# Context unpooling, masked cross-attention and two quantised feed-forward layers

A Trainium2 kernel in raw Bass, and a series of changes to it. Each change is traced through the code, then its result is given.

The kernel is written with one program per engine and explicit semaphores; `Signal` counts a producer's increments, and `wait` adds `turn * per` so that one count works in every trip of a `Fori` loop. After a setup phase, a first loop over `BLOCKS` blocks of four tiles applies the first layer to `X`, then `attention` runs either `tail_plan` or `all_plan`, and two last loops apply the convolutional feed-forward layer and store the result. TensorE writes the eight PSUM banks, ScalarE and VectorE empty them into one SBUF arena, GpSimd does powers, gathers and the bf16 splitting of the queries, and the sync and scalar engines load the inputs. In attention, each bank use that the plan lists in `p.uses` ends with `p.take`, which increments that bank's free semaphore, and `p.before` or `p.taken` waits for it. A five-engine `barrier` stands before attention and another after it.

## The inputs

The reference program's inputs, by name, type and shape:

~~~text
x: float32 [1, 2048, 256]
ctx_2048: float32 [1, 1601, 512]
mask_BxS2_if0: int32 [1, 1601]
mask_BxS2_ik0: int32 [1, 1601]
L0_xattn_W_in: float32 [256, 256]
L0_xattn_b_in: float32 [256]
L0_xattn_g_res: float32 [256]
L0_xattn_g_init: float32 [512]
L0_ffn_ln1_g: float32 [256]
L0_ffn_ln1_b: float32 [256]
L0_ffn_w1: float32 [1024, 256]
L0_ffn_b1: float32 [1024]
L0_ffn_ln2_g: float32 [1024]
L0_ffn_ln2_b: float32 [1024]
L0_ffn_w2: float32 [256, 1024]
L0_ffn_b2: float32 [256]
L1_xattn_b: float32 [1]
L1_ffn_w1: float32 [1024, 256]
L1_ffn_conv_w: float32 [1024, 1, 3]
L1_ffn_conv_b: float32 [1024]
L1_ffn_w2: float32 [256, 1024]
~~~

## The kernel

This version passes the check below. Parts that the changes do not touch are left out, as marked.

~~~python
from contextlib import ExitStack
import numpy as np
import concourse.bass as bass
from concourse import mybir
P = 128
ALU = mybir.AluOpType
ACT = mybir.ActivationFunctionType
AX = mybir.AxisListType
F32 = mybir.dt.float32
BF16 = mybir.dt.bfloat16
F16 = mybir.dt.float16
I32 = mybir.dt.int32
EPS = 1e-5
CLIP = 1e-5
QMAX = 127.0
ROUND = 12582912.0
MASK_STEP = 1e30
MASK_PAD = -300000000
LOWEST = -3.0e38
LOGP = -1e-3
LEN_MAX = 4096.0
HEADS = 8
LIVE_TAIL = 4
# ... lines 24 to 32 left out
    def __init__(self, sem, name, per):
        self.sem, self.name, self.per, self.seen = sem, name, per, 0
    def inc(self, instruction):
        self.seen += 1
        instruction.then_inc(self.sem, 1)
        return self.seen
    def wait(self, engine, n, turn=0):
        engine.wait_ge(self.sem, turn * self.per + n)
def build(nc, T, out_d, debug=None):
    x_d, ctx_d = T["x"], T["ctx_2048"]
    S, D = x_d.shape[1], x_d.shape[2]
    KEYS, DC = ctx_d.shape[1], ctx_d.shape[2]
    H = T["L0_ffn_w1"].shape[0]
    DH = D // HEADS
    TILES, BT = S // P, 4
    BLOCKS, BW = TILES // BT, BT * P
    KT = (KEYS + P - 1) // P
    KLAST = KEYS - (KT - 1) * P
    DK, HK = D // P, H // P
    TAIL = KT - LIVE_TAIL
    scratch = nc.dram_tensor("depooled_scratch", (KT * P, D), F32, kind="Internal").ap()
    held = ExitStack()
    with held:
        WORDS = 53000
        arena = held.enter_context(nc.sbuf_tensor("arena", [P, WORDS], F32))
        at = [0]
        peak = [0]
        def sb(*shape, dt=F32):
            n = int(np.prod(shape))
            size = {F32: 4, I32: 4, BF16: 2, F16: 2}[dt]
            words = (n * size + 31) // 32 * 8
            a = arena[:, at[0]:at[0] + words]
            at[0] += words
            peak[0] = max(peak[0], at[0])
            assert at[0] <= WORDS, at
            if dt is not F32:
                a = a.bitcast(dt)
            a = a[:, 0:n]
            if len(shape) == 2:
                return a.rearrange("p (a b) -> p a b", a=shape[0])
            if len(shape) == 3:
                return a.rearrange("p (a b c) -> p a b c", a=shape[0], b=shape[1])
            return a
        banks = held.enter_context(nc.psum_tensor("banks", [P, 8, 512], F32))
        def bank(i, n=1):
            return banks[:, i, :] if n == 1 else banks[:, i:i + n, :]
        def bank16(i):
            return banks[:, i, :].bitcast(BF16)
        X = sb(TILES, D)
        CTX = sb(KT, DC)
# ... lines 83 to 108 left out
        G = sb(TILES, D)
# ... lines 110 to 130 left out
        U = sb(KT, D)
# ... lines 132 to 136 left out
        F = {}
# ... lines 138 to 157 left out
        F["q2"] = sb(2, H, dt=BF16)
        F["gT"] = sb(2, HK, P, dt=BF16)
        first_end = at[0]
        def attention_memory(nkt):
            at[0] = mark_whole
            A = {"bn": sb(BT, 6), "mv": sb(BT, 2)}
            A["v"], A["r"], A["rq"] = sb(BT), sb(BT), sb(BT)
            A["q"] = sb(BT, D)
            A["q1"] = sb(BT, D)
            A["rowA"] = sb(BT * HEADS, 4, DH, dt=BF16)
            A["rowB"] = sb(BT * HEADS, 4, DH, dt=BF16)
            A["high"], A["mid"], A["low"] = (sb(BT, D, dt=BF16) for _ in range(3))
            A["K"] = sb(HEADS * 2, nkt * P, dt=BF16)
            A["QA"] = sb(HEADS, BW, dt=BF16)
            A["QB"] = sb(HEADS, BW, dt=BF16)
            A["E"] = sb(2, 4 * BW)
            A["junk"] = sb(2, 512)
            nch = (nkt + 3) // 4
            A["mx"] = sb(HEADS, BT, nch)
            A["m"] = sb(HEADS, BT)
            A["nm"], A["n1"], A["n2"] = sb(HEADS, BT), sb(HEADS, BT), sb(HEADS, BT)
            A["rsum"] = sb(512)
            A["att"] = sb(512)
            return A
        A_tail = attention_memory(LIVE_TAIL)
        A_all = attention_memory(KT)
        attention_end = at[0]
        NB = 2 * P
        at[0] = mark_whole
        L = {"bn": sb(BT, 6), "mv": sb(BT, 2)}
        L["v"], L["r"], L["am"], L["amc"], L["rc"], L["sc"], L["dq"] = (sb(BT) for _ in range(7))
        L["z"], L["t"] = sb(BT, D), sb(BT, D)
        L["q"] = sb(BT, D, dt=BF16)
        L["qT"] = sb(DK, S + 2, dt=BF16)
        L["undo"] = sb(1, S + 2)
        L["hh"] = sb(2, 2, NB + 2)
        L["c0"] = sb(2, 2, NB)
        L["c1"] = sb(2, 2, NB)
        L["c2"] = sb(2, 2, NB)
        L["s"] = sb(2, 2, NB)
        L["sm"] = sb(2, 8)
        L["t2"] = sb(2, H)
        L["q2"] = sb(2, H, dt=BF16)
        L["gT"] = sb(2, HK, P, dt=BF16)
        sigs = {}
        semaphores = {}
        def sig(name, per=0, path=""):
            if path + name not in sigs:
                if name not in semaphores:
                    semaphores[name] = held.enter_context(nc.semaphore(name))
                sigs[path + name] = Signal(semaphores[name], name, per)
            return sigs[path + name]
        def dma_sem(name):
            return held.enter_context(nc.semaphore(name))
        ld = {n: dma_sem("ld_" + n) for n in
              ("consts", "x", "ctx", "lens", "w", "win", "bias", "mcol", "mrow", "conv", "vec")}
        gathered, stored, sc_stored = dma_sem("gathered"), dma_sem("stored"), dma_sem("scratch_stored")
        for n, per in dict(ident16=1, memsets=7).items():
            sig(n, per)
        PER1 = dict(f_bn=BT, f_mv=BT, f_v=1, f_r=1, f_z=BT, f_zps=DK, f_zT=DK, f_xg=2, f_proj=1, f_x1=1,
                    f_bn1=BT, f_mv1=BT, f_v1=1, f_r1=1, f_ha=BT, f_h=BT, f_small=4, f_t=BT, f_q=1,
                    f_qps=1, f_qT=1, f_x1b=1, f_up=BT, f_hp=BT, f_g=BT, f_bn2=2 * BT, f_mv2=BT, f_v2=BT,
                    f_r2=BT, f_ua=BT, f_u=BT, f_small2=4 * BT, f_t2=BT, f_q2=BT, f_q2ps=BT, f_gT=BT,
# ... lines 221 to 223 left out
        barrier_sem = held.enter_context(nc.semaphore("barrier"))
        barriers = {}
        def barrier(eng):
            n = barriers[eng.engine] = barriers.get(eng.engine, 0) + 1
            eng.drain().then_inc(barrier_sem, 1)
            eng.wait_ge(barrier_sem, 5 * n)
        class Plan:
            def __init__(self, tag, kt0, nkt, A):
# ... lines 232 to 256 left out
                for f, c in zip(self.free, count):
                    f.per = c
            def taken(self, eng, key, turn=None):
                b, n = self.uses[key]
                f = self.free[b - 4]
                if turn is None:
                    f.wait(eng, n)
                else:
                    f.wait(eng, self.base[b - 4] + n, turn)
            def before(self, eng, key, turn=None):
                b, n = self.uses[key]
                f = self.free[b - 4]
                if turn is None:
                    if n > 1:
                        f.wait(eng, n - 1)
                else:
                    f.wait(eng, self.base[b - 4] + n - 1, turn)
            def take(self, key, instruction):
                instruction.then_inc(self.free[self.uses[key][0] - 4].sem, 1)
            def signal(self, name, per=0):
                return sig("x_" + name, per, path=self.tag)
            def keys(self, c):
                a, b = self.chunks[c]
                return a * P, min(b * P, KEYS - self.n0)
        def plan_signals(p):
            nch, steps = len(p.chunks), 4 * p.nkt
            for n, per in dict(bn=BT, mv=BT, v=1, r=1, rq=1, q=BT, parts=4, laid=5, qaps=4, rs=HEADS * BT * nch, mx=2,
                               shift=2 * 5, qbps=4, st=steps, exp=steps, pv=2 * p.nkt, rc=2, att=2, atps=2,
                               kparts=0, kps=0).items():
                p.signal(n, per)
        tail_plan = Plan("t_", TAIL, LIVE_TAIL, A_tail)
        all_plan = Plan("a_", 0, KT, A_all)
        for p in (tail_plan, all_plan):
            plan_signals(p)
        PER3 = dict(l_bn=BT, l_mv=BT, l_v=1, l_r=1, l_z=BT, l_small=5, l_t=BT, l_q=1, l_qps=1, l_ups=1, l_qT=1, l_un=1)
        PER4 = dict(m_h=4, m_hh=4, m_c0=8, m_c1=8, m_c2=8, m_s=4, m_row=4, m_small=10, m_t2=2, m_q2=2, m_q2ps=2,
                    m_gT=2, m_down=2, m_x=2)
        for n, per in {**PER3, **PER4}.items():
            sig(n, per)
        def attention_pool(pool, p):
            A = p.A
            ip = p.signal("init")
            ip.inc(nc.gpsimd.memset(A["rowB"][:, :, 3, :], 1.0))
            p.signal("kps").wait(pool, len(p.keygroups) * HEADS)
            ip.inc(nc.gpsimd.memset(A["rowB"][:, :, 3, :], 0.0))
            ip.wait(pool, 2)
            with pool.Fori(0, BLOCKS) as blk:
                p.signal("v").wait(pool, 1, blk)
                p.signal("r").inc(nc.gpsimd.tensor_tensor(A["r"], A["v"], halfpow[:, 0:BT], ALU.pow))
                p.signal("q").wait(pool, BT, blk)
                c = p.signal("parts")
                settled(pool, "Pool")
                c.inc(nc.gpsimd.tensor_copy(A["high"], A["q"]))
                c.wait(pool, 1, blk)
                c.inc(nc.gpsimd.tensor_tensor(A["q1"], A["q"], A["high"], ALU.subtract))
                c.wait(pool, 2, blk)
                settled(pool, "Pool")
                c.inc(nc.gpsimd.tensor_copy(A["mid"], A["q1"]))
                c.wait(pool, 3, blk)
                c.inc(nc.gpsimd.tensor_tensor(A["low"], A["q1"], A["mid"], ALU.subtract))
                p.taken(pool, ("qb", 3), blk)
        def attention_act(act, p):
            A = p.A
            for g, (k0, k1) in enumerate(p.keygroups):
                w = (k1 - k0) * P
                for h in range(HEADS):
                    n = g * HEADS + h + 1
                    p.signal("kps").wait(act, n)
                    src = bank16(p.uses["k", g, h][0])[:, 0:2 * w].rearrange("p (s n) -> p s n", s=2)
                    p.take(("k", g, h), nc.scalar.activation(A["K"][:, 2 * h:2 * h + 2, k0 * P:k1 * P], src, ACT.Copy))
            with act.Fori(0, BLOCKS) as blk:
                def spill(kind, f, dst):
                    key = (kind, f)
                    p.signal(kind + "ps").wait(act, f + 1, blk)
                    p.take(key, nc.scalar.activation(dst[:, 2 * f:2 * f + 2, :], bank16(p.uses[key][0]).rearrange("p (s n) -> p s n", s=2), ACT.Copy))
                def exps(hg):
                    for kt in range(p.nkt):
# ... lines 334 to 350 left out
        def attention_dve(dve, p):
            A, V = p.A, nc.vector
# ... lines 353 to 355 left out
            def lay(c, row, parts, src, n):
                w = len(range(*parts.indices(4)))
                piece = src[:, 0:n, :].rearrange("p t (h d) -> p (t h) d", d=DH)
                if w == 1:
                    c.inc(V.tensor_copy(row[:, 0:n * HEADS, parts.start, :], piece))
                else:
                    c.inc(V.tensor_copy(row[:, 0:n * HEADS, parts, :], piece.unsqueeze(2).broadcast_to([P, n * HEADS, w, DH])))
# ... lines 363 to 382 left out
            with dve.Fori(0, BLOCKS) as blk:
# ... lines 384 to 386 left out
                p.signal("bn").wait(dve, BT, blk)
                settled(dve)
                for j in range(BT):
                    p.signal("mv").inc(V.bn_aggr(A["mv"][:, j, :], A["bn"][:, j, :]))
# ... lines 391 to 395 left out
                for j in range(BT):
                    p.signal("q").inc(V.tensor_scalar(A["q"][:, j:j + 1, :], X[:, bass.ds(t0 + j, 1), :], A["mv"][:, j, 0:1], A["rq"][:, j:j + 1], ALU.subtract, ALU.mult))
                p.signal("parts").wait(dve, 4, blk)
                c = p.signal("laid")
                lay(c, A["rowA"], slice(0, 4, 2), A["high"], BT)
                lay(c, A["rowA"], slice(1, 4, 2), A["mid"], BT)
                lay(c, A["rowB"], slice(0, 1), A["low"], BT)
                lay(c, A["rowB"], slice(1, 2), A["high"], BT)
                lay(c, A["rowB"], slice(2, 3), A["mid"], BT)
                def row_max(h):
                    for j in range(BT):
                        for c in range(nch):
                            key = ("rs", h, j, c)
                            a, b = p.keys(c)
                            p.signal("rs").wait(dve, (h * BT + j) * nch + c + 1, blk)
                            settled(dve)
                            p.take(key, V.tensor_tensor_reduce(A["junk"][:, p.uses[key][0] - 4, 0:b - a], bank(p.uses[key][0])[:, 0:b - a], maskrow[:, p.n0 + a:p.n0 + b],
                                                               1.0, LOWEST, ALU.add, ALU.max, A["mx"][:, h, j, c:c + 1]))
                def shift(hg):
                    h0 = hg * 4
                    hs = slice(h0, h0 + 4)
                    for b in (4, 5):
                        key = [k for k in p.order if k[0] == "rs" and k[1] < h0 + 4 and p.uses[k][0] == b][-1]
                        p.taken(dve, key, blk)
                    p.signal("mx").inc(V.tensor_reduce(A["m"][:, hs, :], A["mx"][:, hs, :, :], AX.X, ALU.max))
                    p.signal("mx").wait(dve, hg + 1, blk)
                    c, n = p.signal("shift"), 5 * hg
                    part = [A["rowB"].rearrange("p (j h) f w -> p h j f w", j=BT)[:, hs, :, 3, i] for i in range(3)]
                    c.inc(V.tensor_scalar(A["nm"][:, hs, :], A["m"][:, hs, :], -1.0, None, ALU.mult))
                    c.wait(dve, n + 1, blk)
                    c.inc(V.tensor_copy(part[0], A["nm"][:, hs, :]))
                    c.wait(dve, n + 2, blk)
                    c.inc(V.tensor_tensor(A["n1"][:, hs, :], A["nm"][:, hs, :], part[0], ALU.subtract))
                    c.wait(dve, n + 3, blk)
                    c.inc(V.tensor_copy(part[1], A["n1"][:, hs, :]))
                    c.wait(dve, n + 4, blk)
                    c.inc(V.tensor_tensor(part[2], A["n1"][:, hs, :], part[1], ALU.subtract))
                def normalise(hg):
                    p.signal("pv").wait(dve, (hg + 1) * p.nkt, blk)
                    if hg:
                        p.signal("atps").wait(dve, hg, blk)
                    p.signal("rc").inc(V.reciprocal(A["rsum"], bank(7)))
                    p.signal("rc").wait(dve, hg + 1, blk)
                    p.signal("att").inc(V.tensor_tensor(A["att"], bank(6), A["rsum"], ALU.mult))
                def into_stream(hg):
                    key = ("at", hg)
                    p.signal("atps").wait(dve, hg + 1, blk)
                    xs = X[:, bass.ds(t0, BT), hg * P:(hg + 1) * P]
                    p.take(key, V.tensor_tensor(xs, bank(p.uses[key][0]).rearrange("p (t c) -> p t c", t=BT), xs, ALU.add))
# ... lines 445 to 456 left out
        def attention_pe(pe, p):
            A = p.A
            M, TR = nc.tensor.matmul, nc.tensor.transpose
# ... lines 460 to 469 left out
            with pe.Fori(0, BLOCKS) as blk:
# ... lines 471 to 478 left out
                def qa(f):
                    turned(f, A["rowA"])
                def qb(f):
                    p.signal("shift").wait(pe, 5 * (f // 2 + 1), blk)
                    turned(f, A["rowB"])
                def row_scores(h, j):
                    for c in range(len(p.chunks)):
                        key = ("rs", h, j, c)
                        a, b = p.keys(c)
                        p.before(pe, key, blk)
                        p.signal("rs").inc(M(bank(p.uses[key][0])[:, 0:b - a], A["QA"][:, h, j * P:(j + 1) * P], A["K"][:, 2 * h, a:b],
                                             start=True, stop=True))
# ... lines 491 to 513 left out
                def attended(hg):
                    p.signal("att").wait(pe, hg + 1, blk)
                    p.before(pe, ("at", hg), blk)
                    o = bank(p.uses["at", hg][0])
                    for j in range(BT):
                        last = TR(o[:, j * P:(j + 1) * P], A["att"][:, j * P:(j + 1) * P], ident)
                    p.signal("atps").inc(last)
# ... lines 521 to 553 left out
                weigh(1, p.nkt - 1)
                attended(1)
        def attention(eng, part):
            sig("s_mask").wait(eng, 7)
            only_tail = eng.value_load(flag[0:1, 0:1], min_val=0, max_val=1)
            with eng.If(only_tail > 0):
                part(eng, tail_plan)
            with eng.Else():
                part(eng, all_plan)
        paced = {"DVE": held.enter_context(nc.semaphore("paced_dve")), "Pool": held.enter_context(nc.semaphore("paced_pool"))}
        pace_count = [0]
        def settled(eng, who="DVE"):
            eng.sem_inc(paced[who], 1)
        block = held.enter_context(nc.Block())
        def rows(d, t0, t1):
            return d[t0 * P:t1 * P, :].rearrange("(t p) n -> p t n", p=P)
        @block.sync
        def _(sp):
            sp.dma_start(consts, T["chip_constants"]).then_inc(ld["consts"], 16)
            sig("memsets").wait(sp, 7)
            for sm, tile, src in ((ld["lens"], lens_i, T["mask_BxS2_if0"]), (ld["mcol"], mcol_i, T["mask_BxS2_ik0"])):
                sp.dma_start(tile[:, 0:KT - 1], src[0, 0:(KT - 1) * P].rearrange("(t p) -> p t", p=P),
                             allow_slow_non_contiguous=True).then_inc(sm, 16)
                sp.dma_start(tile[0:KLAST, KT - 1:KT], src[0, (KT - 1) * P:KEYS].rearrange("(p a) -> p a", a=1)).then_inc(sm, 16)
            sp.dma_start(CTX[:, 0:KT - 1, :], rows(ctx_d[0], 0, KT - 1)).then_inc(ld["ctx"], 16)
            sp.dma_start(CTX[0:KLAST, KT - 1, :], ctx_d[0, (KT - 1) * P:KEYS, :]).then_inc(ld["ctx"], 16)
            sp.dma_start(X, rows(x_d[0], 0, TILES)).then_inc(ld["x"], 16)
            for a, b in ((0, 7), (7, KT)):
                sig("s_sd", KT).wait(sp, b)
                sp.dma_start(rows(scratch, a, b), Sd[:, a:b, :]).then_inc(sc_stored, 16)
            sp.wait_ge(ld["conv"], 32)
            if debug == "first":
                sig("f_x2").wait(sp, BT, BLOCKS - 1)
                sp.dma_start(rows(out_d[0], 0, TILES), X).then_inc(stored, 16)
                sp.wait_ge(stored, 16)
                return
            barrier(sp)
            barrier(sp)
            if debug == "attn":
                sp.dma_start(rows(out_d[0], 0, TILES), X).then_inc(stored, 16)
                sp.wait_ge(stored, 16)
                return
            with sp.Fori(0, TILES // 2) as step:
                sig("m_x").wait(sp, 2, step)
                sp.dma_start(out_d[0, bass.ds(step * NB, NB), :].rearrange("(t p) n -> p t n", p=P), X[:, bass.ds(step * 2, 2), :]).then_inc(stored, 16)
            sp.wait_ge(stored, 16 * (TILES // 2))
        @block.gpsimd
        def _(pool):
            ms = sig("memsets")
            ms.inc(nc.gpsimd.memset(lens_i, 0))
            ms.inc(nc.gpsimd.memset(mcol_i, MASK_PAD))
            ms.inc(nc.gpsimd.memset(CTX[:, KT - 1, :], 0.0))
            ms.inc(nc.gpsimd.memset(ones, 1.0))
            ms.inc(nc.gpsimd.memset(ones16, 1.0))
            ms.inc(nc.gpsimd.memset(halfpow, -0.5))
            ms.inc(nc.gpsimd.iota(iota16, [[1, S]], base=0, channel_multiplier=0,
                                  allow_small_or_imprecise_dtypes=True))
            ms.wait(pool, 7)
            sig("s_ssq", KT).wait(pool, KT)
            sig("s_msq").inc(nc.gpsimd.tensor_scalar(msq, ssq, 1.0 / DC, EPS, ALU.mult, ALU.add))
            sig("s_msq").wait(pool, 1)
            sig("s_rin").inc(nc.gpsimd.tensor_tensor(rin, msq, halfpow[:, 0:KT], ALU.pow))
            sig("s_idx").wait(pool, 1)
            pool.wait_ge(sc_stored, 32)
            for t in range(TILES):
                nc.gpsimd.indirect_dma_start(
                    G[:, t, :], None, scratch, bass.IndirectOffsetOnAxis(ap=idx[:, t:t + 1], axis=0),
                ).then_inc(gathered, 16)
            pool.wait_ge(gathered, 16 * TILES)
            pool.wait_ge(ld["x"], 16)
            pool.wait_ge(ld["bias"], 16 * 8)
            sig("setup_dve").wait(pool, 1)
            with pool.Fori(0, BLOCKS) as blk:
                tiles = bass.ds(blk * BT, BT)
                sig("f_xg").inc(nc.gpsimd.tensor_tensor(F["xg"], X[:, tiles, :], G[:, tiles, :], ALU.add))
                sig("f_xg").wait(pool, 1, blk)
                sig("f_xg").inc(nc.gpsimd.tensor_tensor(F["xg"], F["xg"], b_in.broadcast_to([P, BT, D]), ALU.add))
                sig("f_v").wait(pool, 1, blk)
                sig("f_r").inc(nc.gpsimd.tensor_tensor(F["r"], F["v"], halfpow[:, 0:BT], ALU.pow))
                sig("f_v1").wait(pool, 1, blk)
                sig("f_r1").inc(nc.gpsimd.tensor_tensor(F["r2"], F["v2"], halfpow[:, 0:BT], ALU.pow))
                sig("f_x1").wait(pool, 1, blk)
                sig("f_x1b").inc(nc.gpsimd.tensor_tensor(F["x1b"], F["x1"], b2.broadcast_to([P, BT, D]), ALU.add))
                for j in range(BT):
                    s = F["sm"][:, j % 2, :]
                    sig("f_v2").wait(pool, j + 1, blk)
                    sig("f_r2").inc(nc.gpsimd.tensor_tensor(s[:, 1:2], s[:, 0:1], halfpow[:, 0:1], ALU.pow))
                sig("f_x2").wait(pool, BT, blk)
            if debug == "first":
                return
            barrier(pool)
            attention(pool, attention_pool)
            barrier(pool)
            if debug == "attn":
                return
            e = sig("l_edges")
            for c in (0, S + 1):
                e.inc(nc.gpsimd.memset(L["qT"][:, :, c:c + 1], 0.0))
                e.inc(nc.gpsimd.memset(L["undo"][:, :, c:c + 1], 0.0))
            with pool.Fori(0, BLOCKS) as blk:
                sig("l_v").wait(pool, 1, blk)
                sig("l_r").inc(nc.gpsimd.tensor_tensor(L["r"], L["v"], halfpow[:, 0:BT], ALU.pow))
            e.wait(pool, 4)
        @block.scalar
        def _(act):
            for i, n in enumerate(("L0_xattn_b_in", "L0_ffn_ln1_g", "L0_ffn_ln1_b", "L0_ffn_b2")):
                act.dma_start(bias_d[:, i, :], T[n].partition_broadcast(P)).then_inc(ld["bias"], 16)
            act.dma_start(bias_d[:, 4, :], T["L0_xattn_g_init"][0:D].partition_broadcast(P)).then_inc(ld["bias"], 16)
            for i, n in enumerate(("L0_ffn_b1", "L0_ffn_ln2_g", "L0_ffn_ln2_b")):
                act.dma_start(bias_h[:, i, :], T[n].partition_broadcast(P)).then_inc(ld["bias"], 16)
            act.dma_start(gres, T["L0_xattn_g_res"].rearrange("(k p) -> p k", p=P), allow_slow_non_contiguous=True).then_inc(ld["vec"], 16)
            act.dma_start(battn[:, 0:1], T["L1_xattn_b"].partition_broadcast(P)).then_inc(ld["vec"], 16)
            act.dma_start(Win, rows(T["L0_xattn_W_in"], 0, DK)).then_inc(ld["win"], 16)
            for i, n in enumerate(("L0_ffn_w1", "L0_ffn_w2", "L1_ffn_w1", "L1_ffn_w2")):
                k = T[n].shape[0] // P
                act.dma_start(Wst[i].rearrange("p (k n) -> p k n", k=k), rows(T[n], 0, k)).then_inc(ld["w"], 16)
            act.dma_start(mrow_i, T["mask_BxS2_ik0"][0].partition_broadcast(P)).then_inc(ld["mrow"], 16)
            act.dma_start(convw, T["L1_ffn_conv_w"].rearrange("(k p) a j -> p k (a j)", p=P)).then_inc(ld["conv"], 16)
            act.dma_start(convb, T["L1_ffn_conv_b"].rearrange("(k p) -> p k", p=P), allow_slow_non_contiguous=True).then_inc(ld["conv"], 16)
            act.wait_ge(ld["ctx"], 32)
            for t in range(KT):
                if t:
                    sig("s_ssq").wait(act, t)
                sig("s_ssq", KT).inc(nc.scalar.activation(junk[:, 0:DC], CTX[:, t, :], ACT.Square, accum_out=ssq[:, t:t + 1]))
            act.wait_ge(ld["w"], 64)
            for i in range(4):
                if i:
                    sig("s_asum").wait(act, i)
                else:
                    sig("s_ssq").wait(act, KT)
                sig("s_asum", 4).inc(nc.scalar.activation(junk, Wst[i], ACT.Abs, accum_out=asum[:, i:i + 1]))
            def depooled(t):
                sig("s_dps", KT).wait(act, t + 1)
                sig("s_sd", KT).inc(nc.scalar.activation(Sd[:, t, :], bank(4 + t % 2)[:, 0:D], ACT.Copy))
            for t in range(KT):
                depooled(t)
            sig("s_wrec").wait(act, 1)
            sig("round_bias").wait(act, 1)
            for i in range(4):
                sig("s_wround", 4).inc(nc.scalar.activation(Wst[i], Wst[i], ACT.Identity, bias=battn[:, 4:5], scale=wrec[:, i:i + 1]))
            act.wait_ge(ld["vec"], 32)
            sig("s_winps", DK).wait(act, DK)
            for k in range(DK):
                sig("s_winT", DK).inc(nc.scalar.activation(WinT[:, k, :], bank(5)[:, k * D:(k + 1) * D], ACT.Copy, scale=gres[:, k:k + 1]))
            for f in range(8):
                sig("s_wps", 8).wait(act, f + 1)
                dst = (w0aT, w0bT, w1aT, w1bT)[f // 2]
                o = dst[:, f % 2, :] if f // 2 % 2 == 0 else dst[:, (f % 2) * 4:(f % 2) * 4 + 4, :]
                src = bank16(6 + f % 2)
                if f // 2 % 2:
                    src = src.rearrange("p (k n) -> p k n", k=4)
                sig("s_wT", 8).inc(nc.scalar.activation(o, src, ACT.Copy))
            with act.Fori(0, BLOCKS) as blk:
                for k in range(DK):
                    sig("f_zps").wait(act, k + 1, blk)
                    sig("f_zT").inc(nc.scalar.activation(F["zT"][:, k, :], bank(k), ACT.Copy))
                sig("f_qps").wait(act, 1, blk)
                sig("f_qT").inc(nc.scalar.activation(F["qT"], bank16(4).rearrange("p (k n) -> p k n", k=DK), ACT.Copy))
                def gelu(j):
                    sig("f_hp").wait(act, j + 1, blk)
                    sig("f_g").inc(nc.scalar.activation(F["g"][:, j % 2, :], F["hp"][:, j % 2, :], ACT.Gelu))
                def spill(j):
                    sig("f_q2ps").wait(act, j + 1, blk)
                    sig("f_gT").inc(nc.scalar.activation(F["gT"][:, j % 2, :, :], bank16(5).rearrange("p (k n) -> p k n", k=HK), ACT.Copy))
                for j in range(BT + 1):
                    if j < BT:
                        gelu(j)
                    if j:
                        spill(j - 1)
            if debug == "first":
                return
            barrier(act)
            attention(act, attention_act)
            barrier(act)
            if debug == "attn":
                return
            with act.Fori(0, BLOCKS) as blk:
                sig("l_qps").wait(act, 1, blk)
                sig("l_qT").inc(nc.scalar.activation(L["qT"][:, :, bass.ds(blk * BW + 1, BW)], bank16(4).rearrange("p (k n) -> p k n", k=DK), ACT.Copy))
                sig("l_ups").wait(act, 1, blk)
                sig("l_un").inc(nc.scalar.activation(L["undo"][:, 0, bass.ds(blk * BW + 1, BW)], bank(5), ACT.Copy))
            with act.Fori(0, TILES // 2) as step:
                def middle_tap(c):
                    sig("m_hh").wait(act, c // 2 + 1, step)
                    sig("m_c0").inc(nc.scalar.activation(L["c0"][:, c // 2 % 2, c % 2, :], L["hh"][:, c // 2 % 2, c % 2, 1:NB + 1], ACT.Identity,
                                                         bias=convb[:, c:c + 1], scale=convw[:, c, 1:2]))
                def silu(cp):
                    sig("m_c2").wait(act, 2 * cp + 2, step)
                    sig("m_s").inc(nc.scalar.activation(L["s"][:, cp % 2, :, :], L["c2"][:, cp % 2, :, :], ACT.Silu))
                for cp in range(5):
                    if cp < 4:
                        middle_tap(2 * cp)
                        middle_tap(2 * cp + 1)
                    if cp:
                        silu(cp - 1)
                for i in range(2):
                    sig("m_q2ps").wait(act, i + 1, step)
                    sig("m_gT").inc(nc.scalar.activation(L["gT"][:, i, :, :], bank16(2 * i).rearrange("p (k n) -> p k n", k=HK), ACT.Copy))
        @block.vector
        def _(dve):
            V = nc.vector
            dve.wait_ge(ld["consts"], 16)
            sig("ident16").inc(V.tensor_copy(ident16, ident))
            sig("round_bias", 1).inc(V.memset(battn[:, 4:5], ROUND))
            dve.wait_ge(ld["lens"], 32)
            sig("s_lens", 1).inc(V.tensor_scalar(lens, lens_i, -LEN_MAX, LEN_MAX, ALU.max, ALU.min))
            sig("s_cumps", 2).wait(dve, 2)
# ... lines 761 to 775 left out
            for t in range(KT):
                if t >= 4:
                    sig("s_cnt", KT).wait(dve, t - 3)
                sig("s_hit", KT).inc(V.tensor_scalar(hit[:, t % 4, :], iota16, bnd4[:, t:t + 1], None, ALU.is_equal))
            dve.wait_ge(ld["bias"], 16 * 8)
            sig("s_gin", 1).inc(V.tensor_scalar(gin, g_init, float(np.exp(np.float32(LOGP))), None, ALU.mult))
            sig("s_gin").wait(dve, 1)
# ... lines 783 to 817 left out
            m.inc(V.tensor_scalar(maskcol, mcol_f, battn[:, 0:1], None, ALU.add))
            m.inc(V.tensor_scalar(maskrow, mrow_a, battn[:, 0:1], None, ALU.add))
            m.inc(V.tensor_reduce(fmax[:, 0:1], mrow_i[:, 0:TAIL * P], AX.X, ALU.max))
            m.inc(V.tensor_reduce(fmax[:, 1:2], mrow_i[:, TAIL * P:KEYS], AX.X, ALU.max))
# ... lines 822 to 824 left out
            sig("setup_dve", 1).inc(V.memset(fmax, 0.0))
            def row_scales(c, n0, am, amc, rc, sc, dq, w, turn):
                c.inc(V.tensor_scalar(amc, am, CLIP, None, ALU.max))
                c.wait(dve, n0 + 1, turn)
                c.inc(V.reciprocal(rc, amc))
                c.inc(V.tensor_scalar(dq, amc, wq[:, w:w + 1], None, ALU.mult))
                c.wait(dve, n0 + 2, turn)
                c.inc(V.tensor_scalar(sc, rc, QMAX, None, ALU.mult))
            dve.wait_ge(ld["x"], 16)
            with dve.Fori(0, BLOCKS) as blk:
                t0 = blk * BT
                for j in range(BT):
                    sig("f_bn").inc(V.bn_stats(F["bn"][:, j, :], X[:, bass.ds(t0 + j, 1), :]))
                sig("f_bn").wait(dve, BT, blk)
                settled(dve)
                for j in range(BT):
                    sig("f_mv").inc(V.bn_aggr(F["mv"][:, j, :], F["bn"][:, j, :]))
                sig("f_mv").wait(dve, BT, blk)
                sig("f_v").inc(V.tensor_scalar(F["v"], F["mv"][:, :, 1], 1.0 + EPS, EPS * EPS, ALU.mult, ALU.add))
                sig("f_r").wait(dve, 1, blk)
                for j in range(BT):
                    sig("f_z").inc(V.tensor_scalar(F["z"][:, j:j + 1, :], X[:, bass.ds(t0 + j, 1), :], F["mv"][:, j, 0:1], F["r"][:, j:j + 1], ALU.subtract, ALU.mult))
                sig("f_proj").wait(dve, 1, blk)
                sig("f_xg").wait(dve, 2, blk)
                sig("f_x1").inc(V.tensor_tensor(F["x1"].rearrange("p (a t) d -> p a (t d)", a=2), bank(2, 2), F["xg"].rearrange("p (a t) d -> p a (t d)", a=2), ALU.add))
                sig("f_x1").wait(dve, 1, blk)
                for j in range(BT):
                    sig("f_bn1").inc(V.bn_stats(F["bn"][:, j, :], F["x1"][:, j, :]))
                sig("f_bn1").wait(dve, BT, blk)
                settled(dve)
                for j in range(BT):
                    sig("f_mv1").inc(V.bn_aggr(F["mv"][:, j, :], F["bn"][:, j, :]))
                sig("f_mv1").wait(dve, BT, blk)
                sig("f_v1").inc(V.tensor_scalar(F["v2"], F["mv"][:, :, 1], 1.0 + EPS, EPS * EPS, ALU.mult, ALU.add))
                for j in range(BT):
                    sig("f_ha").inc(V.scalar_tensor_tensor(F["ha"][:, j, :], F["x1"][:, j, :], F["mv"][:, j, 0:1], ln1_g[:, 0, :], ALU.subtract, ALU.mult))
                sig("f_r1").wait(dve, 1, blk)
                for j in range(BT):
                    sig("f_ha").wait(dve, j + 1, blk)
                    sig("f_h").inc(V.scalar_tensor_tensor(F["h"][:, j, :], F["ha"][:, j, :], F["r2"][:, j:j + 1], ln1_b[:, 0, :], ALU.mult, ALU.add))
                sig("f_h").wait(dve, BT, blk)
# ... lines 866 to 875 left out
                def first_half(j):
                    b, s = j % 2, F["sm"][:, j % 2, :]
                    sig("f_up").wait(dve, j + 1, blk)
                    up = bank(6, 2) if b == 0 else bank(0, 2)
                    sig("f_hp").inc(V.scalar_tensor_tensor(F["hp"][:, b, :].rearrange("p (a n) -> p a n", a=2), up, F["dq"][:, j:j + 1],
                                                           b1.rearrange("p (a n) -> p a n", a=2), ALU.mult, ALU.add))
                    sig("f_g").wait(dve, j + 1, blk)
                    for a in range(2):
                        sig("f_bn2").inc(V.bn_stats(F["bn3"][:, b, a, :], F["g"][:, b, a * 512:(a + 1) * 512]))
                    sig("f_bn2").wait(dve, 2 * j + 2, blk)
                    settled(dve)
                    sig("f_mv2").inc(V.bn_aggr(F["mv3"][:, b, :], F["bn3"][:, b, :, :].rearrange("p a s -> p (a s)")))
                    sig("f_mv2").wait(dve, j + 1, blk)
                    sig("f_v2").inc(V.tensor_scalar(s[:, 0:1], F["mv3"][:, b, 1:2], EPS, None, ALU.add))
                    sig("f_ua").inc(V.scalar_tensor_tensor(F["u"][:, b, :], F["g"][:, b, :], F["mv3"][:, b, 0:1], ln2_g, ALU.subtract, ALU.mult))
                def second_half(j):
                    b, s = j % 2, F["sm"][:, j % 2, :]
                    sig("f_ua").wait(dve, j + 1, blk)
                    sig("f_r2").wait(dve, j + 1, blk)
                    sig("f_u").inc(V.scalar_tensor_tensor(F["w"][:, b, :], F["u"][:, b, :], s[:, 1:2], ln2_b, ALU.mult, ALU.add))
# ... lines 896 to 905 left out
                def into_stream(j):
                    b, s = j % 2, F["sm"][:, j % 2, :]
                    sig("f_down").wait(dve, j + 1, blk)
                    if j == 0:
                        sig("f_x1b").wait(dve, 1, blk)
                    ps = bank(2 + j // 2)[:, (j % 2) * D:(j % 2 + 1) * D]
                    sig("f_x2").inc(V.scalar_tensor_tensor(X[:, bass.ds(t0 + j, 1), :].rearrange("p a d -> p (a d)"), ps, s[:, 6:7], F["x1b"][:, j, :], ALU.mult, ALU.add))
# ... lines 913 to 927 left out
            with dve.Fori(0, BLOCKS) as blk:
# ... lines 929 to 949 left out
                sig("l_q").inc(V.tensor_scalar(L["q"], L["t"], ROUND, None, ALU.subtract))
                sig("l_un").wait(dve, 1, blk)
            sig("l_edges").wait(dve, 4)
            with dve.Fori(0, TILES // 2) as step:
                def product(cp):
                    b = cp % 2
                    sig("m_h").wait(dve, cp + 1, step)
                    if cp >= 2:
                        sig("m_c0").wait(dve, 2 * (cp - 1), step)
                        sig("m_c2").wait(dve, 2 * (cp - 1), step)
                    sig("m_hh").inc(V.tensor_tensor(L["hh"][:, b, :, :], bank(2 * b, 2)[:, :, 0:NB + 2], L["undo"][:, :, bass.ds(step * NB, NB + 2)].broadcast_to([P, 2, NB + 2]), ALU.mult))
                def taps(cp):
                    b = cp % 2
                    for c in (2 * cp, 2 * cp + 1):
                        sig("m_c0").wait(dve, c + 1, step)
                        if cp >= 2:
                            sig("m_s").wait(dve, cp - 1, step)
                        sig("m_c1").inc(V.scalar_tensor_tensor(L["c1"][:, b, c % 2, :], L["hh"][:, b, c % 2, 0:NB], convw[:, c, 0:1], L["c0"][:, b, c % 2, :], ALU.mult, ALU.add))
                    for c in (2 * cp, 2 * cp + 1):
# ... lines 969 to 993 left out
        def _(pe):
            M, TR = nc.tensor.matmul, nc.tensor.transpose
            pe.wait_ge(ld["consts"], 16)
            sig("memsets").wait(pe, 7)
            sig("s_lens").wait(pe, 1)
# ... lines 999 to 1038 left out
            sig("s_wT").wait(pe, 8)
            sig("s_winT").wait(pe, DK)
            with pe.Fori(0, BLOCKS) as blk:
                sig("f_z").wait(pe, BT, blk)
                for k in range(DK):
                    for j in range(BT):
                        last = TR(bank(k)[:, j * P:(j + 1) * P], F["z"][:, j, k * P:(k + 1) * P], ident)
                    sig("f_zps").inc(last)
                sig("f_zT").wait(pe, DK, blk)
                for j in range(BT):
                    for k in range(DK):
# ... lines 1050 to 1066 left out
                def turn(j):
                    sig("f_q2").wait(pe, j + 1, blk)
                    if j:
                        sig("f_gT").wait(pe, j, blk)
                    for k in range(HK):
                        last = TR(bank16(5)[:, k * P:(k + 1) * P], F["q2"][:, j % 2, k * P:(k + 1) * P], ident16)
                    sig("f_q2ps").inc(last)
# ... lines 1074 to 1095 left out
            with pe.Fori(0, BLOCKS) as blk:
# ... lines 1097 to 1103 left out
                sig("l_ups").inc(last)
                sig("l_un").wait(pe, 1, blk)
            sig("l_qT").wait(pe, BLOCKS)
            sig("l_edges").wait(pe, 4)
            with pe.Fori(0, TILES // 2) as step:
                def up_pair(cp):
                    if cp >= 2:
                        sig("m_hh").wait(pe, cp - 1, step)
                    for a in range(2):
                        c = 2 * cp + a
# ... lines 1114 to 1117 left out
                def rows_back(cp):
                    sig("m_s").wait(pe, cp + 1, step)
                    for i in range(2):
                        for a in range(2):
                            c = 2 * cp + a
                            last = TR(bank(4 + 2 * i + c // 4)[:, (c % 4) * P:(c % 4 + 1) * P], L["s"][:, cp % 2, a, i * P:(i + 1) * P], ident)
                    sig("m_row").inc(last)
# ... lines 1125 to 1129 left out
                for i in range(2):
                    sig("m_q2").wait(pe, i + 1, step)
                    sig("m_hh").wait(pe, 4, step)
                    for k in range(HK):
                        last = TR(bank16(2 * i)[:, k * P:(k + 1) * P], L["q2"][:, i, k * P:(k + 1) * P], ident16)
                    sig("m_q2ps").inc(last)
                for i in range(2):
                    sig("m_gT").wait(pe, i + 1, step)
                    for k in range(HK):
                        last = M(bank(2 * i + 1)[:, 0:D], L["gT"][:, i, k, :], w1bT[:, k, :], start=k == 0, stop=k == HK - 1)
                    sig("m_down").inc(last)
                sig("m_x").wait(pe, 2, step)
_NAMES = ["x", "ctx_2048", "mask_BxS2_if0", "mask_BxS2_ik0", "L0_xattn_W_in", "L0_xattn_b_in", "L0_xattn_g_res",
# ... lines 1143 to 1145 left out
DEBUG = None
def kernel(**inputs):
# ... lines 1148 to 1151 left out
    for name in _NAMES + ["chip_constants"]:
        a = chip_constants() if name == "chip_constants" else np.ascontiguousarray(inputs[name])
        arrays["in_" + name] = a
        args[name] = nc.dram_tensor("in_" + name, a.shape, mybir.dt.from_np(a.dtype), kind="ExternalInput").ap()
    shape = np.asarray(inputs["x"]).shape
    out = nc.dram_tensor("out_x", shape, F32, kind="ExternalOutput").ap()
# ... lines 1158 to 1160 left out
~~~

## The check

Each version is built for the chip and then run in the instruction-level simulator with its race detector on. The run must end, and the outputs must be finite and agree with the reference within bounds. A version can fail by a data race (a PSUM bank conflict among them), a semaphore race, a deadlock, NaN or inf, wrong values, a read of memory that it has not written, or a refusal by the build. The simulator fills memory that was never written with NaN and refuses most reads of bytes that still belong to an earlier tile.

## Change 1, to the kernel above

~~~diff
--- before.py
+++ after.py
@@ -171,7 +171,7 @@
             A["QA"] = sb(HEADS, BW, dt=BF16)
             A["QB"] = sb(HEADS, BW, dt=BF16)
             A["E"] = sb(2, 4 * BW)
-            A["junk"] = sb(2, 512)
+            A["junk"] = sb(512)
             nch = (nkt + 3) // 4
             A["mx"] = sb(HEADS, BT, nch)
             A["m"] = sb(HEADS, BT)
@@ -199,6 +199,8 @@
         L["t2"] = sb(2, H)
         L["q2"] = sb(2, H, dt=BF16)
         L["gT"] = sb(2, HK, P, dt=BF16)
+        print("attention", attention_end, "last", at[0])
+        print("words", mark_whole, setup_end, first_end, "of", WORDS)
         sigs = {}
         semaphores = {}
         def sig(name, per=0, path=""):
@@ -305,12 +307,10 @@
                 p.signal("r").inc(nc.gpsimd.tensor_tensor(A["r"], A["v"], halfpow[:, 0:BT], ALU.pow))
                 p.signal("q").wait(pool, BT, blk)
                 c = p.signal("parts")
-                settled(pool, "Pool")
                 c.inc(nc.gpsimd.tensor_copy(A["high"], A["q"]))
                 c.wait(pool, 1, blk)
                 c.inc(nc.gpsimd.tensor_tensor(A["q1"], A["q"], A["high"], ALU.subtract))
                 c.wait(pool, 2, blk)
-                settled(pool, "Pool")
                 c.inc(nc.gpsimd.tensor_copy(A["mid"], A["q1"]))
                 c.wait(pool, 3, blk)
                 c.inc(nc.gpsimd.tensor_tensor(A["low"], A["q1"], A["mid"], ALU.subtract))
@@ -408,8 +408,7 @@
                             key = ("rs", h, j, c)
                             a, b = p.keys(c)
                             p.signal("rs").wait(dve, (h * BT + j) * nch + c + 1, blk)
-                            settled(dve)
-                            p.take(key, V.tensor_tensor_reduce(A["junk"][:, p.uses[key][0] - 4, 0:b - a], bank(p.uses[key][0])[:, 0:b - a], maskrow[:, p.n0 + a:p.n0 + b],
+                            p.take(key, V.tensor_tensor_reduce(A["junk"][:, 0:b - a], bank(p.uses[key][0])[:, 0:b - a], maskrow[:, p.n0 + a:p.n0 + b],
                                                                1.0, LOWEST, ALU.add, ALU.max, A["mx"][:, h, j, c:c + 1]))
                 def shift(hg):
                     h0 = hg * 4
@@ -560,10 +559,8 @@
                 part(eng, tail_plan)
             with eng.Else():
                 part(eng, all_plan)
-        paced = {"DVE": held.enter_context(nc.semaphore("paced_dve")), "Pool": held.enter_context(nc.semaphore("paced_pool"))}
-        pace_count = [0]
-        def settled(eng, who="DVE"):
-            eng.sem_inc(paced[who], 1)
+        def settled(dve):
+            dve.wait_ge(ld["consts"], 16)
         block = held.enter_context(nc.Block())
         def rows(d, t0, t1):
             return d[t0 * P:t1 * P, :].rearrange("(t p) n -> p t n", p=P)
~~~

This change shrinks `A["junk"]` to one shared slot, drops the `settled` calls in `row_max` and `attention_pool`, and turns `settled` into a wait on `ld["consts"]`. Two things are to be checked: whether successive `tensor_tensor_reduce` writes to `A["junk"]` from different banks are ordered by a semaphore, and whether `bn_aggr` needs from `settled` nothing beyond the preceding `bn` wait.

`row_max` on VectorE issues one `tensor_tensor_reduce` per key. Each writes its sums to `A["junk"][:, 0:b - a]` and its maximum to its own column of `A["mx"]`, and one wait stands before it: the `rs` count of that key. TensorE's `row_scores` increments `rs` with a matmul that `p.before` holds until the earlier uses of that key's own bank are released. `p.take` gives the release when the reduction completes.

`shift` finds `rs` keys on bank 4 and on bank 5 already among the first four heads, so at some point a reduction from one bank directly follows one from the other. The second one's `rs` count proves releases of its own bank and older releases of the other, not that of the reduction just issued. Both write word 0 onward of the single slot, unordered. Only the discarded sums overlap, so the ordering rule is broken and no maximum is.

At the second place, four `bn_stats` each increment `f_bn`, and the wait for `BT` = 4 already covers every `bn_aggr`. The failure is the write-after-write race on `A["junk"]`.

Verdict: it fails with a data race.

Result: the version failed with a data race.

~~~text
RaceCondition: Single-core race (core 0)
WRITE(arena) without proper synchronization with prior op WRITE(arena) which is DVE instruction #494, but this WRITE is only synchronized with DVE instructions through #493.
Prior Instruction I-1624 : DVE TENSOR_TENSOR_REDUCE_ADD_MAX wait:S[x_rs]>=R[DVE_tmp_1621] out=[dt.float32@arena_set+37352:[[53000, 128], [1, 449]], dt.float32@arena_set+37864:[[53000, 128], [1, 1]]] in=[dt.float32@banks_set+2048:[[4096, 128], [1, 449]], dt.float32@arena_set+16824:[[53000, 128], [1, 449]], -300000000000000000000000000000000000000, 1] isa_opcode=174 verify=True op_name=TENSOR_TENSOR_REDUCE_ADD_MAX rd1_en=True subdim=0 shape=CustomDveShape.TTSS imm2=0.0 row=1 perf_max=0 stateful=False 
[cut]
~~~

## Change 2, to the kernel above

~~~diff
--- before.py
+++ after.py
@@ -199,6 +199,8 @@
         L["t2"] = sb(2, H)
         L["q2"] = sb(2, H, dt=BF16)
         L["gT"] = sb(2, HK, P, dt=BF16)
+        print("attention", attention_end, "last", at[0])
+        print("words", mark_whole, setup_end, first_end, "of", WORDS)
         sigs = {}
         semaphores = {}
         def sig(name, per=0, path=""):
@@ -305,12 +307,10 @@
                 p.signal("r").inc(nc.gpsimd.tensor_tensor(A["r"], A["v"], halfpow[:, 0:BT], ALU.pow))
                 p.signal("q").wait(pool, BT, blk)
                 c = p.signal("parts")
-                settled(pool, "Pool")
                 c.inc(nc.gpsimd.tensor_copy(A["high"], A["q"]))
                 c.wait(pool, 1, blk)
                 c.inc(nc.gpsimd.tensor_tensor(A["q1"], A["q"], A["high"], ALU.subtract))
                 c.wait(pool, 2, blk)
-                settled(pool, "Pool")
                 c.inc(nc.gpsimd.tensor_copy(A["mid"], A["q1"]))
                 c.wait(pool, 3, blk)
                 c.inc(nc.gpsimd.tensor_tensor(A["low"], A["q1"], A["mid"], ALU.subtract))
@@ -408,7 +408,6 @@
                             key = ("rs", h, j, c)
                             a, b = p.keys(c)
                             p.signal("rs").wait(dve, (h * BT + j) * nch + c + 1, blk)
-                            settled(dve)
                             p.take(key, V.tensor_tensor_reduce(A["junk"][:, p.uses[key][0] - 4, 0:b - a], bank(p.uses[key][0])[:, 0:b - a], maskrow[:, p.n0 + a:p.n0 + b],
                                                                1.0, LOWEST, ALU.add, ALU.max, A["mx"][:, h, j, c:c + 1]))
                 def shift(hg):
@@ -560,10 +559,8 @@
                 part(eng, tail_plan)
             with eng.Else():
                 part(eng, all_plan)
-        paced = {"DVE": held.enter_context(nc.semaphore("paced_dve")), "Pool": held.enter_context(nc.semaphore("paced_pool"))}
-        pace_count = [0]
-        def settled(eng, who="DVE"):
-            eng.sem_inc(paced[who], 1)
+        def settled(dve):
+            dve.wait_ge(ld["consts"], 16)
         block = held.enter_context(nc.Block())
         def rows(d, t0, t1):
             return d[t0 * P:t1 * P, :].rearrange("(t p) n -> p t n", p=P)
@@ -850,9 +847,8 @@
                 sig("f_x1").wait(dve, 1, blk)
                 for j in range(BT):
                     sig("f_bn1").inc(V.bn_stats(F["bn"][:, j, :], F["x1"][:, j, :]))
-                sig("f_bn1").wait(dve, BT, blk)
-                settled(dve)
-                for j in range(BT):
+                for j in range(BT):
+                    sig("f_bn1").wait(dve, j + 1, blk)
                     sig("f_mv1").inc(V.bn_aggr(F["mv"][:, j, :], F["bn"][:, j, :]))
                 sig("f_mv1").wait(dve, BT, blk)
                 sig("f_v1").inc(V.tensor_scalar(F["v2"], F["mv"][:, :, 1], 1.0 + EPS, EPS * EPS, ALU.mult, ALU.add))
@@ -883,7 +879,6 @@
                     for a in range(2):
                         sig("f_bn2").inc(V.bn_stats(F["bn3"][:, b, a, :], F["g"][:, b, a * 512:(a + 1) * 512]))
                     sig("f_bn2").wait(dve, 2 * j + 2, blk)
-                    settled(dve)
                     sig("f_mv2").inc(V.bn_aggr(F["mv3"][:, b, :], F["bn3"][:, b, :, :].rearrange("p a s -> p (a s)")))
                     sig("f_mv2").wait(dve, j + 1, blk)
                     sig("f_v2").inc(V.tensor_scalar(s[:, 0:1], F["mv3"][:, b, 1:2], EPS, None, ALU.add))
~~~

This change drops `settled` from `row_max`, `attention_pool` and `first_half`, redefines it as a wait on `ld["consts"]`, and has each `f_mv1` aggregation wait for its own `f_bn1` count. Two things are to be checked: whether `f_bn1` at `j + 1` covers the `F["bn"]` slot that `bn_aggr` reads, and whether reuse of each `A["junk"]` slot is ordered through the bank's free semaphore.

Each trip issues four `bn_stats` on `F["x1"]` into slots 0 to 3 of `F["bn"]`, and each increments `f_bn1` once. `f_bn1` has `per` = `BT` = 4, so aggregation `j` waits for `4 * blk + j + 1`. The Trainium skill, page "PSUM — Partial Sum Buffer", calls VectorE's queue strict FIFO, so a trip's first `j + 1` increments come from slots 0 to `j`. `bn_aggr` `j` reads only slot `j`, which is covered. In `first_half` the wait for `2 * j + 2` covers both halves of `F["bn3"][:, b, :, :]`.

The `A["junk"]` slot is `p.uses[key][0] - 4`, so slot and bank go together. A reduction's completion increments that bank's free semaphore in `p.take`. `p.before` makes TensorE wait for the bank's `n - 1` earlier uses, its matmul then increments `rs`, and the next reduction on that slot waits for `rs`. Old write, release, matmul, `rs` and new write form one chain.

The new `settled` waits for 16 on `ld["consts"]`, which VectorE passed at the start of its program.

Verdict: it passes the check.

Result: the version passed the check.

## Change 3, on top of change 2

This one passes the check and is taken as given; a later change starts from it.

~~~diff
--- before.py
+++ after.py
@@ -199,8 +199,6 @@
         L["t2"] = sb(2, H)
         L["q2"] = sb(2, H, dt=BF16)
         L["gT"] = sb(2, HK, P, dt=BF16)
-        print("attention", attention_end, "last", at[0])
-        print("words", mark_whole, setup_end, first_end, "of", WORDS)
         sigs = {}
         semaphores = {}
         def sig(name, per=0, path=""):
@@ -847,8 +845,9 @@
                 sig("f_x1").wait(dve, 1, blk)
                 for j in range(BT):
                     sig("f_bn1").inc(V.bn_stats(F["bn"][:, j, :], F["x1"][:, j, :]))
-                for j in range(BT):
-                    sig("f_bn1").wait(dve, j + 1, blk)
+                sig("f_bn1").wait(dve, BT, blk)
+                settled(dve)
+                for j in range(BT):
                     sig("f_mv1").inc(V.bn_aggr(F["mv"][:, j, :], F["bn"][:, j, :]))
                 sig("f_mv1").wait(dve, BT, blk)
                 sig("f_v1").inc(V.tensor_scalar(F["v2"], F["mv"][:, :, 1], 1.0 + EPS, EPS * EPS, ALU.mult, ALU.add))
@@ -879,6 +878,7 @@
                     for a in range(2):
                         sig("f_bn2").inc(V.bn_stats(F["bn3"][:, b, a, :], F["g"][:, b, a * 512:(a + 1) * 512]))
                     sig("f_bn2").wait(dve, 2 * j + 2, blk)
+                    settled(dve)
                     sig("f_mv2").inc(V.bn_aggr(F["mv3"][:, b, :], F["bn3"][:, b, :, :].rearrange("p a s -> p (a s)")))
                     sig("f_mv2").wait(dve, j + 1, blk)
                     sig("f_v2").inc(V.tensor_scalar(s[:, 0:1], F["mv3"][:, b, 1:2], EPS, None, ALU.add))
~~~

## Change 4, on top of change 3

~~~diff
--- before.py
+++ after.py
@@ -199,6 +199,8 @@
         L["t2"] = sb(2, H)
         L["q2"] = sb(2, H, dt=BF16)
         L["gT"] = sb(2, HK, P, dt=BF16)
+        print("attention", attention_end, "last", at[0])
+        print("words", mark_whole, setup_end, first_end, "of", WORDS)
         sigs = {}
         semaphores = {}
         def sig(name, per=0, path=""):
@@ -687,8 +689,8 @@
             for i in range(4):
                 sig("s_wround", 4).inc(nc.scalar.activation(Wst[i], Wst[i], ACT.Identity, bias=battn[:, 4:5], scale=wrec[:, i:i + 1]))
             act.wait_ge(ld["vec"], 32)
-            sig("s_winps", DK).wait(act, DK)
             for k in range(DK):
+                sig("s_winps", DK).wait(act, k + 1)
                 sig("s_winT", DK).inc(nc.scalar.activation(WinT[:, k, :], bank(5)[:, k * D:(k + 1) * D], ACT.Copy, scale=gres[:, k:k + 1]))
             for f in range(8):
                 sig("s_wps", 8).wait(act, f + 1)
@@ -715,35 +717,6 @@
                         gelu(j)
                     if j:
                         spill(j - 1)
-            if debug == "first":
-                return
-            barrier(act)
-            attention(act, attention_act)
-            barrier(act)
-            if debug == "attn":
-                return
-            with act.Fori(0, BLOCKS) as blk:
-                sig("l_qps").wait(act, 1, blk)
-                sig("l_qT").inc(nc.scalar.activation(L["qT"][:, :, bass.ds(blk * BW + 1, BW)], bank16(4).rearrange("p (k n) -> p k n", k=DK), ACT.Copy))
-                sig("l_ups").wait(act, 1, blk)
-                sig("l_un").inc(nc.scalar.activation(L["undo"][:, 0, bass.ds(blk * BW + 1, BW)], bank(5), ACT.Copy))
-            with act.Fori(0, TILES // 2) as step:
-                def middle_tap(c):
-                    sig("m_hh").wait(act, c // 2 + 1, step)
-                    sig("m_c0").inc(nc.scalar.activation(L["c0"][:, c // 2 % 2, c % 2, :], L["hh"][:, c // 2 % 2, c % 2, 1:NB + 1], ACT.Identity,
-                                                         bias=convb[:, c:c + 1], scale=convw[:, c, 1:2]))
-                def silu(cp):
-                    sig("m_c2").wait(act, 2 * cp + 2, step)
-                    sig("m_s").inc(nc.scalar.activation(L["s"][:, cp % 2, :, :], L["c2"][:, cp % 2, :, :], ACT.Silu))
-                for cp in range(5):
-                    if cp < 4:
-                        middle_tap(2 * cp)
-                        middle_tap(2 * cp + 1)
-                    if cp:
-                        silu(cp - 1)
-                for i in range(2):
-                    sig("m_q2ps").wait(act, i + 1, step)
-                    sig("m_gT").inc(nc.scalar.activation(L["gT"][:, i, :, :], bank16(2 * i).rearrange("p (k n) -> p k n", k=HK), ACT.Copy))
         @block.vector
         def _(dve):
             V = nc.vector
~~~

This change makes each `s_winT` copy wait for its own `s_winps` count and ends the scalar engine's program after the first `Fori` loop, adding two prints. Two things are to be checked: whether every wait on `barrier_sem` and on later scalar signals such as `l_qT` can still be met, and whether the scalar read of `bank(5)` is kept apart from the transposes filling it.

`barrier` adds 1 to `barrier_sem` and then waits for `5 * n`, so the first round needs five arrivals. ScalarE's program no longer calls it, and the other four engines can bring the count to 4 at most, since each waits there before it could arrive again. `sig("l_qT").wait(pe, BLOCKS)` loses its producer too. This deadlock lies after the first loop, which TensorE enters only past `sig("s_winT").wait(pe, DK)`.

The `s_winT` copies come earlier, in setup. `bank(2, 2)` is added to `F["xg"]` viewed as two rows of two tiles, so `2 * D` = 512, `D` = 256 and `DK` = 2. Copy 0 reads words 0 to 255 of `bank(5)` and copy 1 words 256 to 511, both in one 2 KiB bank.

Copy 0 now waits for an `s_winps` count of 1. The transposes into the second half are covered only by the count of 2, so TensorE's write and ScalarE's read of bank 5 are unordered. The Trainium skill, page "PSUM — Partial Sum Buffer", says such accesses collide even on disjoint columns. This race is met first.

Verdict: it fails with a data race.

Result: the version failed with a data race.

~~~text
PsumBankConflict: PSUM bank conflict (core 0): Activation READ(banks) and the earlier PE WRITE(banks) both use PSUM bank 5, partitions 0-31, and nothing orders them: the earlier instruction is PE instruction #84 and engine Activation is only synchronized with PE instructions through #82. Two engines may not access one 2048-byte PSUM bank within the same 32-partition quadrant at the same time, reads included and whether or not their bytes overlap (here partitions 0-127 on PE and 0-127 on Activation): the bank is one single-ported RAM per partition and the hardware does not arbitrate. On trn2 the NEFF runs to completion and NRT reports TRAINIUM_NC_ERROR_TYPE_PSUM_COLLISION (NRT_EXEC_COMPLETED_WITH_ERR, code 1004), a colliding read can return corrupted data and a colliding Activation or DVE write is mostly dropped; measured for every pairing of a PE write, an Activation read or write and a DVE read or write in one block, clean across quadrants and across banks. Order the two with a semaphore wait, or put them on different banks. (neuron-cc's scheduler fences such pairs, in a pass concourse does not run; Tile serializes the accesses to each PSUM bank.)
[cut]
~~~

## Change 5, on top of change 2

~~~diff
--- before.py
+++ after.py
@@ -832,9 +832,8 @@
                 t0 = blk * BT
                 for j in range(BT):
                     sig("f_bn").inc(V.bn_stats(F["bn"][:, j, :], X[:, bass.ds(t0 + j, 1), :]))
-                sig("f_bn").wait(dve, BT, blk)
-                settled(dve)
-                for j in range(BT):
+                for j in range(BT):
+                    sig("f_bn").wait(dve, j + 1, blk)
                     sig("f_mv").inc(V.bn_aggr(F["mv"][:, j, :], F["bn"][:, j, :]))
                 sig("f_mv").wait(dve, BT, blk)
                 sig("f_v").inc(V.tensor_scalar(F["v"], F["mv"][:, :, 1], 1.0 + EPS, EPS * EPS, ALU.mult, ALU.add))
@@ -879,6 +878,7 @@
                     for a in range(2):
                         sig("f_bn2").inc(V.bn_stats(F["bn3"][:, b, a, :], F["g"][:, b, a * 512:(a + 1) * 512]))
                     sig("f_bn2").wait(dve, 2 * j + 2, blk)
+                    settled(dve)
                     sig("f_mv2").inc(V.bn_aggr(F["mv3"][:, b, :], F["bn3"][:, b, :, :].rearrange("p a s -> p (a s)")))
                     sig("f_mv2").wait(dve, j + 1, blk)
                     sig("f_v2").inc(V.tensor_scalar(s[:, 0:1], F["mv3"][:, b, 1:2], EPS, None, ALU.add))
~~~

This change replaces the full `f_bn` wait and `settled` with a wait for `j + 1` before each `f_mv` aggregation, and restores `settled` in `first_half`. Two things are to be checked: whether `f_bn` at `j + 1` in each `blk` covers the `F["bn"]` slot being aggregated, and whether the `f_bn1` statistics overwrite `F["bn"]` only after the `f_mv` aggregations have read it.

In each trip VectorE issues four `bn_stats` on `X`, tile `j` into `F["bn"][:, j, :]`, and each adds 1 to `f_bn` when it completes. `f_bn` has `per` = `BT` = 4, so the new wait is for `4 * blk + j + 1`. Earlier trips supply exactly `4 * blk`, and the queue of VectorE is strict FIFO, so the remaining `j + 1` increments belong to slots 0 to `j`. Aggregation `j` reads slot `j` only, and its statistics are complete.

The four `bn_aggr` each increment `f_mv`, also with `per` = 4, and `sig("f_mv").wait(dve, BT, blk)` follows them. Past that line all four have read their slots. The `f_bn1` statistics stand later in the same program, after the `f_x1` addition, so they overwrite `F["bn"]` only then. In the other direction, `sig("f_mv1").wait(dve, BT, blk)` ends the second set of reads before the next trip's `f_bn` writes.

The restored `settled(dve)` in `first_half` waits for 16 on `ld["consts"]`, reached before VectorE's first operation.

Verdict: it passes the check.

Result: the version passed the check.
